# A change to a kernel

A Trainium2 kernel in raw Bass. Each change is traced through the code before it is run; then its result is given, and at the end why.

## The inputs

The reference program's inputs, by name, type and shape:

~~~text
x: float32 [128, 128, 256]
ctx_1024: float32 [128, 128, 256]
L0_attn_W_qkv: float32 [256, 768]
L0_attn_b_qkv: float32 [768]
L0_attn_W_proj: float32 [256, 256]
L0_attn_b_proj: float32 [256]
L0_xattn_Wi_w: float32 [8, 768]
L0_xattn_Wi_b: float32 [8]
L0_xattn_Wf_w: float32 [8, 768]
L0_xattn_Wf_b: float32 [8]
L0_xattn_gn_w: float32 [256]
L0_xattn_gn_b: float32 [256]
L0_ffn_W1: float32 [1024, 256]
L0_ffn_b1: float32 [1024]
L0_ffn_W2: float32 [256, 1024]
L0_ffn_b2: float32 [256]
L0_ffn_scale: float32 []
~~~

## The kernel

This version passes the check below. Parts that the changes do not touch are left out, as marked.

~~~python
from contextlib import ExitStack
import math
import numpy as np
import concourse.bass as bass
from concourse import mybir
F32 = mybir.dt.float32
BF16 = mybir.dt.bfloat16
F32R = mybir.dt.float32r
ACT = mybir.ActivationFunctionType
ALU = mybir.AluOpType
AX_X = mybir.AxisListType.X
P = 128
D = 256
S = 128
G = 4
# ... lines 16 to 21 stand in the diff
R = 4
CB = 4
U = D // CB
EPS = 1e-5
SCALE = (D // 16) ** -0.5
TAU = math.sqrt(HD)
# ... lines 28 to 34 left out
class Stage:
# ... lines 36 to 38 left out
    def on(self, it):
        return not isinstance(it, int) or self.first <= it <= self.last
class Counter:
    def __init__(self, handle, stage, per, base):
        self.h, self.stage, self.per, self.base = handle, stage, per, base
    def at(self, it, k):
        if isinstance(it, int) and it < self.stage.first:
            return self.base
        if isinstance(it, int) and it > self.stage.last:
            return self.base + self.stage.steps * self.per
        return it * self.per + (self.base + k - self.stage.first * self.per)
class Chain:
    def __init__(self, handle, per):
        self.h, self.per, self.total = handle, per, 0
    def start(self, it):
        self.it, self.k = it, 0
# ... lines 55 to 71 left out
def build(nc, x, ctx_in, W_qkv, b_qkv, W_proj, b_proj, Wi_w, Wi_b, Wf_w, Wf_b, gn_w, gn_b,
# ... lines 73 to 78 left out
    CROSS = Stage(1, NG)
    FFN = Stage(2, NG + 1)
    ctx = ExitStack()
    with ctx:
        def sb(name, shape, dt=F32):
            return ctx.enter_context(nc.sbuf_tensor(name, shape, dt))
# ... lines 85 to 87 left out
        def per_step(name, stage, per):
            c = Counter(sem(name), stage, per, 0 if stage is COMING else 1)
            if stage is not COMING:
                opened.append(c)
            return c
        def run(engine, step, chain=None):
# ... lines 94 to 112 left out
        WgT = sb("WgT", [P, 4, 32])
# ... lines 114 to 118 left out
        sel_g = sb("sel_g", [P, G, CB * R])
        bias_row = sb("bias_row", [P, 1])
        pick = sb("pick", [96, 32], BF16)
        ident_h = sb("ident_h", [P, P], BF16)
        later = sb("later", [P, P], BF16)
# ... lines 124 to 143 left out
        PT = sb("PT", [P, N])
        pxT = sb("pxT", [P, KD, N])
# ... lines 146 to 152 stand in the diff
        xg = sb("xg", [P, G, D])
        gate = sb("gate", [P, P])
# ... lines 155 to 161 left out
        parts = sb("parts", [99, 2, P], BF16)
        moving = sb("moving", [99, G * HEADS, P], BF16)
# ... lines 164 to 170 stand in the diff
        v32 = sb("v32", [P, G * HEADS])
        cden = sb("cden", [P, G * HEADS])
        harg = sb("harg", [P, G * HEADS])
        hrs0 = sb("hrs0", [P, G * HEADS])
        htmp = sb("htmp", [P, G * HEADS])
        hrs = sb("hrs", [P, G * HEADS])
# ... lines 177 to 182 left out
        Z = sb("Z", [P, KD, G, 32])
        tok = sb("tok", [P, S])
        Zo = sb("Zo", [P, KD, 32])
        E = sb("E", [P, 2, P])
        T = sb("T", [P, N])
        Ev = sb("Ev", [P, D])
# ... lines 189 to 199 left out
        def bank(name):
            return ctx.enter_context(nc.psum_tensor(name, [P, 512], F32))
        TAB = [bank("TA"), bank("TB")]
        UAB = [bank("UA"), bank("UB")]
        DD = bank("DD")
        QQ = bank("QQ")
        PV = bank("PV")
        GT = bank("GT")
        UP = UAB + [PV, TAB[1]]
        QKB = [TAB[0], QQ, GT, DD]
        DB = [DD, QQ]
# ... lines 211 to 213 left out
        w1n = [raw[:, 1024 * i:1024 * i + 1024].rearrange("p (q d) -> p q d", q=4) for i in range(2)]
        w2n = [raw[:, 2048 + 1024 * i:3072 + 1024 * i] for i in range(2)]
# ... lines 216 to 223 stand in the diff
        bp_b = sc[:, 0:D]
        RAWB = UAB + [PV, GT, DD, QQ] + UAB
# ... lines 226 to 239 left out
        blocks_loaded = per_step("blocks_loaded", SELF, HEADS * 16)
        e_loaded = per_step("e_loaded", CROSS, 16)
# ... lines 242 to 247 stand in the diff
        qT_mm = per_step("qT_mm", COMING, 2)
        gate_mm = per_step("gate_mm", CROSS, 1)
# ... lines 250 to 254 left out
        PT_mm = per_step("PT_mm", SELF, 1)
# ... lines 256 to 262 stand in the diff
        down_mm = per_step("down_mm", FFN, G)
# ... lines 264 to 272 left out
        QKs_ok = per_step("QKs_ok", CROSS, 8)
        h_ok = per_step("h_ok", FFN, KH)
        lnsig_ok = per_step("lnsig_ok", CROSS, 1)
        probs_ok = per_step("probs_ok", SELF, 1)
# ... lines 277 to 283 stand in the diff
        gT_ok = per_step("gT_ok", FFN, 1)
# ... lines 285 to 297 left out
        parts_ok = per_step("parts_ok", CROSS, 1)
# ... lines 299 to 305 stand in the diff
        x3_ok = per_step("x3_ok", CROSS, 1)
        ot_ok = per_step("ot_ok", FFN, G)
        xb_ok = per_step("xb_ok", SELF, 1)
        vc_ok = per_step("vc_ok", CROSS, 1)
# ... lines 310 to 317 left out
        row = lambda a: a.rearrange("(o n) -> o n", o=1).broadcast_to([P, a.shape[0]])
        def w1_turned(i):
            return RAWB[i][:, :].rearrange("p (r u c) -> p r u c", r=2, c=CB)
        def w1_parts(i):
            half = slice((i % 2) * 512, (i % 2) * 512 + 512)
            return [w[:, i // 2, half].rearrange("p (r c u) -> p r u c", r=2, c=CB) for w in (W1h, W1l)]
        block = ctx.enter_context(nc.Block())
        @block.sync
        def _(sp):
            def load(dst, src, signal=s_load):
                sp.dma_start(dst, src, allow_slow_non_contiguous=True).then_inc(signal, 16)
            sp.dma_start(xin[:, :, :], x_g[0]).then_inc(x_loaded.h, 16)
            load(wn, W_qkv.rearrange("(k p) e -> p k e", p=P), s_load_a)
            load(wp, W_proj.rearrange("(k p) o -> p k o", p=P), s_load_a)
# ... lines 332 to 338 left out
            for c in range(CB):
                load(b1c[64 * (c % 2):64 * (c % 2) + 64, c // 2:KH:2],
                     b1.rearrange("(r u c) -> u r c", r=R, c=CB)[:, :, c])
# ... lines 342 to 344 left out
            sp.wait_ge(s_zero, 1)
# ... lines 346 to 348 left out
            load(Ev[BIAS_ROW:BIAS_ROW + 1, :], b2.rearrange("(o n) -> o n", o=1), s_gbias)
            def e_rows(it):
                sp.wait_ge(up_mm.h, up_mm.at(it, KH))
                sp.wait_ge(xn_ok[2].h, xn_ok[2].at(it, 1))
                sp.dma_start(E[0::8, :, :], xn3[1:2 * R:2, :, :].rearrange("r b (j c) -> r b j c", j=2))\
                  .then_inc(e_loaded.h, 16)
            def t_rows(it):
                sp.wait_ge(t_ok.h, t_ok.at(it, 1))
                sp.wait_ge(up_mm.h, up_mm.at(it, 0))
                for b in range(G):
                    sp.dma_start(T[8 * b::32, b * S:(b + 1) * S], tok[32 * b:32 * b + R, :])\
                      .then_inc(t_loaded.h, 16)
            def ev_rows(it):
                sp.wait_ge(adapt_mm.h, adapt_mm.at(it, 0))
                for r in range(R):
                    for b in range(G):
                        sp.dma_start(Ev[8 * b + r::32, r * U:(r + 1) * U],
                                     xn3[9 + 2 * r:10 + 2 * r, b, :].rearrange("o (c u) -> o c u", c=CB))\
                          .then_inc(ev_loaded.h, 16)
            def step(it):
                if FFN.on(it):
                    t_rows(it)
# ... lines 371 to 376 stand in the diff
                if CROSS.on(it):
                    sp.wait_ge(parts_ok.h, parts_ok.at(it, 1))
                    for i in range(3):
                        sp.dma_start(moving[96 + i:97 + i, :, :], parts[32 * i:32 * i + 32, 1, :])\
                          .then_inc(moving_loaded.h, 16)
                if FFN.on(it):
                    ev_rows(it)
                if SELF.on(it):
                    sp.wait_ge(y_ok.h, y_ok.at(it, 1))
                    for h in range(HEADS):
                        sp.dma_start(ctx_blocks[32 * (h % 4):32 * (h % 4) + 32, h // 4, :, :],
                                     c_blocks[it][:, :, 32 * h:32 * h + 32]).then_inc(blocks_loaded.h, 16)
                if CROSS.on(it):
                    e_rows(it)
                if FFN.on(it):
                    sp.wait_ge(ot_ok.h, ot_ok.at(it, G))
                    sp.dma_start(o_g[it - 2], ot[:, :, :]).then_inc(stored.h, 16)
            run(sp, step)
            sp.wait_ge(x_loaded.h, x_loaded.at(LAST, 0))
            sp.wait_ge(e_loaded.h, e_loaded.at(LAST, 0))
            sp.wait_ge(ctx_loaded.h, ctx_loaded.at(LAST, 0))
            sp.wait_ge(stored.h, stored.at(LAST + 1, 0))
        @block.gpsimd
        def _(pool):
# ... lines 401 to 404 left out
            pool.memset(ident_h[:, :], 0.0)
            pool.memset(later[:, :], 0.0)
# ... lines 407 to 419 left out
            pool.affine_select(out=ident_h[:, :], in_=ident_h[:, :], compare_op=ALU.not_equal, fill=1.0,
                               base=0, pattern=[[-1, P]], channel_multiplier=1)
            pool.affine_select(out=later[:, :], in_=later[:, :], compare_op=ALU.is_ge, fill=-1e30,
                               base=0, pattern=[[1, P]], channel_multiplier=-1)
            v = centre[:, P:P + 4]
            pool.affine_select(out=v, in_=v, compare_op=ALU.not_equal, fill=1.0, base=1 - HD,
                               pattern=[[-HD, 4]], channel_multiplier=1)
            pool.memset(vc[:, :, HD - 1::HD], 1.0)
# ... lines 428 to 433 left out
                               base=-BIAS_ROW, pattern=[[-1, 1]], channel_multiplier=1)
# ... lines 435 to 441 stand in the diff
            def step(it):
                if CROSS.on(it):
# ... lines 444 to 447 left out
                    pool.tensor_tensor(xg[:, :, :], x2[:, :, :], gnb_b[:, :].unsqueeze(1).broadcast_to([P, G, D]),
                                       ALU.add).then_inc(xg_ok.h, 1)
                if SELF.on(it):
# ... lines 451 to 453 left out
                    pool.tensor_tensor(x2[:, :, :], xin[:, :, :], cvp[:, :].unsqueeze(1).broadcast_to([P, G, D]),
                                       ALU.add).then_inc(xb_ok.h, 1)
                if CROSS.on(it):
                    pool.wait_ge(ctx_loaded.h, ctx_loaded.at(it, 0))
                    pool.wait_ge(pv_mm.h, pv_mm.at(it, 0))
                    heads = ctxn[:, :, :].rearrange("p b (h d) -> p (b h) d", h=HEADS)
                    pool.tensor_tensor(vc[:, :, :].rearrange("p b (h d) -> p (b h) d", h=HEADS)[:, :, 0:HD - 1],
                                       heads[:, :, 0:HD - 1],
                                       heads[:, :, HD - 1:HD].broadcast_to([P, G * HEADS, HD - 1]),
                                       ALU.subtract).then_inc(vc_ok.h, 1)
                    for b in range(G):
                        pool.wait_ge(HT_ok.h, HT_ok.at(it, b + 1))
                        pool.tensor_tensor(Ng[:, b, :].rearrange("p (k n) -> p k n", k=2), HT[:, b % 2, :, 0:P],
                                           gnw_b[:, :].rearrange("p (k n) -> p k n", k=2), ALU.mult)\
# ... lines 468 to 470 left out
        def _(act):
            a = a_chain
            def ln_root(i, it):
                act.wait_ge(ve_ok[i].h, ve_ok[i].at(it, 1))
                a.link(act, act.activation(lv[i][:, :], ve[i][:, :], ACT.Ln))
                act.activation(rs0[i][:, :], lv[i][:, :], ACT.Exp, scale=-0.5).then_inc(rs0_ok[i].h, 1)
# ... lines 477 to 480 left out
            act.activation(rs0[0][:, :], lv[0][:, :], ACT.Exp, scale=-0.5).then_inc(rs0_ok[0].h, 1)
            def evac(it, mm, ok, banks, dst, free):
                for c in range(KD):
# ... lines 484 to 487 left out
                    act.activation(dst[:, c, :], banks[c][:, :], ACT.Copy).then_inc(ok.h, 1)
            def evac_xn1T(it):
                evac(it, xn1T_mm, xn1T_ok, TAB, xn1T, [score_mm])
            def evac_xn2T(it):
                for c in range(KD):
# ... lines 493 to 496 left out
                    act.activation(xn2T[:, c, :], DB[1 - c][:, :], ACT.Copy).then_inc(xn2T_ok.h, 1)
# ... lines 498 to 504 stand in the diff
            evac_qT(-1, 0)
            evac_qT(-1, 1)
            def step(it):
                a.start(it)
                if FFN.on(it):
                    for c in range(KD):
# ... lines 511 to 513 left out
                        act.activation(xn3T[:, c, :], (QQ, DD)[c][:, :], ACT.Copy).then_inc(xn3T_ok.h, 1)
                    for c in range(KD):
                        act.activation(xn3h[:, c, :], (QQ, DD)[c][:, :], ACT.Copy).then_inc(xn3h_ok.h, 1)
                if CROSS.on(it):
                    evac_xn2T(it)
                if FFN.on(it):
                    act.wait_ge(x3_ok.h, x3_ok.at(it, 0))
                    act.wait_ge(stored.h, stored.at(it, 0))
                    act.activation(ot[:, :, :], x3[:, :, :], ACT.Copy).then_inc(xf_ok.h, 1)
                if CROSS.on(it):
                    act.wait_ge(gate_ok.h, gate_ok.at(it, 1))
                    a.link(act, act.activation(gabs[:, :], gate[:, :], ACT.Abs))
                    a.link(act, act.activation(lsig[:, :], gabs[:, :], ACT.Exp, scale=-1.0))
                    act.activation(gabs[:, :], lsig[:, :], ACT.Ln, bias=1.0).then_inc(lnsig_ok.h, 1)
                if SELF.on(it):
                    act.wait_ge(score_mm.h, score_mm.at(it, 1))
                    act.wait_ge(rowterm_ok.h, rowterm_ok.at(it, 1))
                    for b in range(G):
                        ins = act.activation(sc[:, b * S:(b + 1) * S], TAB[0][:, b * S:(b + 1) * S], ACT.Identity,
                                             bias=rowterm[:, b:b + 1], scale=SCALE)
                    ins.then_inc(sc_ok.h, 1)
                if isinstance(it, int) and it == 0:
                    for i in range(4):
                        act.wait_ge(raw_mm, i + 1)
                        hi, _ = w1_parts(i)
                        act.activation(hi, w1_turned(i), ACT.Copy).then_inc(raw_hi, 1)
                if FFN.on(it):
                    act.preload_act_table(ACT.Gelu)
                def keep_qk(t):
                    act.wait_ge(qk_mm.h, qk_mm.at(it, t + 1))
# ... lines 544 to 551 stand in the diff
                        keep_qk(0)
                        keep_qk(1)
                    if FFN.on(it):
                        act.wait_ge(up_mm.h, up_mm.at(it, i + 1))
                        act.activation(hs_all[:, hc, :], UP[i % 4][:, :], ACT.Gelu, bias=b1c[:, hc:hc + 1])\
# ... lines 557 to 566 stand in the diff
                    act.wait_ge(ht_mm.h, ht_mm.at(it, max(b - 1, 0)))
                    act.activation(HS[:, b % 2, :], PB[b % 2][:, 0:D], ACT.Copy).then_inc(HS_ok.h, 1)
                def ht(b):
# ... lines 570 to 573 left out
                    act.activation(HT[:, b % 2, :, :].rearrange("p k n -> p (k n)"), PB[b % 2][:, 0:2 * (P + 4)], ACT.Copy).then_inc(HT_ok.h, 1)
# ... lines 575 to 577 left out
                def exps():
                    act.wait_ge(y_ok.h, y_ok.at(it, 1))
                    for b in range(G):
                        ins = act.activation(y[:, b * S:(b + 1) * S], y[:, b * S:(b + 1) * S], ACT.Exp,
                                             bias=nmx[:, b:b + 1], accum_out=psums[:, b:b + 1])
                    ins.then_inc(probs_ok.h, 1)
                def px_copy(m):
                    act.wait_ge(px_mm.h, px_mm.at(it, m + 1))
                    act.activation(pxT[:, m, :], TAB[m][:, :], ACT.Copy).then_inc(px_ok.h, 1)
                def PT_copy():
                    act.wait_ge(PT_mm.h, PT_mm.at(it, 1))
                    act.activation(PT[:, :], TAB[1][:, :], ACT.Copy).then_inc(PT_ok.h, 1)
                cross, own, coming = CROSS.on(it), SELF.on(it), COMING.on(it)
                if cross:
# ... lines 592 to 614 stand in the diff
                    ht(1)
                if own:
                    px_copy(1)
                if isinstance(it, int) and it == 0:
                    for i in range(4):
                        act.wait_ge(raw_mm, 5 + i)
                        act.activation(W2f[:, 2 * i:2 * i + 2, :],
# ... lines 622 to 630 stand in the diff
                    act.wait_ge(harg_ok.h, harg_ok.at(it, 1))
                    a.link(act, act.activation(htmp[:, :], harg[:, :], ACT.Ln))
                    act.activation(hrs0[:, :], htmp[:, :], ACT.Exp, scale=-0.5).then_inc(hrs0_ok.h, 1)
# ... lines 634 to 646 left out
        def _(dve):
            v = v_chain
            setup = [0]
            def done(ins):
                setup[0] += 1
                ins.then_inc(s_set_v, 1)
                dve.wait_ge(s_set_v, setup[0])
# ... lines 654 to 658 left out
            def ln_moments(i, link):
# ... lines 660 to 663 left out
                dve.tensor_scalar(mean[i][:, :], mean[i][:, :], 0.5, None, ALU.mult)
                dve.tensor_scalar(ve[i][:, :], ve[i][:, :], 1.0 / D, EPS, ALU.mult, ALU.add)
                link(dve.scalar_tensor_tensor(half_gap[i][:, :], half_gap[i][:, :], 0.25, half_gap[i][:, :],
                                              ALU.mult, ALU.mult))
# ... lines 668 to 673 left out
            def ln_apply(i, X, Xn):
                for b in range(G):
# ... lines 676 to 679 left out
                    ins = dve.tensor_scalar(dst, src, mean[i][:, b:b + 1], rs[i][:, b:b + 1], ALU.subtract, ALU.mult)
                ins.then_inc(xn_ok[i].h, 1)
            dve.wait_ge(x_loaded.h, 16)
            ln_stats(0, xin, done)
            dve.wait_ge(rs0_ok[0].h, 1)
            ln_scale(0, done)
            ln_apply(0, xin, xn1)
            dve.wait_ge(s_load_a, 16 * LOADS_A)
            done(dve.tensor_copy(bB, bcol[:, 2:6].rearrange("p (w k) -> p w k", w=2).unsqueeze(3)
                                 .broadcast_to([P, 2, KD, P])))
            done(dve.tensor_tensor(wgn[0:16, 0:D], wg3[:, D:2 * D], wg3[:, 2 * D:3 * D], ALU.add))
            n = 0
            for w in range(3):
                n += 1
                dve.wait_ge(s_set_pe, n)
                done(dve.tensor_copy(wT[:, w, :, :].rearrange("p k d -> p (k d)"), TAB[w % 2][:, :]))
            for k in range(KD):
                n += 1
                dve.wait_ge(s_set_pe, n)
                done(dve.tensor_copy(A_w[:, k, :], UAB[k][:, 0:D]))
            for k in range(KD):
                n += 1
                dve.wait_ge(s_set_pe, n)
                done(dve.tensor_copy(Wvp[:, k, :], UAB[k][:, 0:D]))
            n += 1
            dve.wait_ge(s_set_pe, n)
            done(dve.tensor_scalar(wrow[:, :], DD[:, 0:D], SCALE, None, ALU.mult))
            done(dve.tensor_tensor(cvp[:, :], DD[:, D:2 * D], bp_b, ALU.add))
            done(dve.tensor_copy(cq[:, :], QQ[:, 0:KD]))
            done(dve.tensor_scalar(c0[:, :], QQ[:, KD:KD + 1], SCALE, None, ALU.mult))
# ... lines 710 to 713 left out
            done(dve.tensor_reduce(own_g[:, :], sel_g[:, :, :], AX_X, ALU.add))
            done(dve.tensor_scalar(own_g[:, :], own_g[:, :], sc_b[:, 0:1], bias_row[:, 0:1], ALU.mult, ALU.add))
            dve.wait_ge(s_gbias, 16 * (2 * G + 1))
            done(dve.tensor_copy(WgT[:, :, 0:16], PV[:, 0:64].rearrange("p (k n) -> p k n", k=4)))
# ... lines 718 to 723 stand in the diff
            done(dve.tensor_scalar(last_dim[:, :], last_dim[:, :], -1.0, 1.0, ALU.mult, ALU.add))
            done(dve.tensor_tensor(centre[:, 0:P], centre[:, 0:P], ident[:, :], ALU.add))
            done(dve.tensor_scalar(centre[:, 0:P], centre[:, 0:P], last_dim[:, 0:1], None, ALU.mult))
            done(dve.tensor_copy(moving[0:96, :, :], pick[:, :].unsqueeze(2).broadcast_to([96, G * HEADS, P])))
            def row_terms(it, link):
                for b in range(G):
                    product = (sc, band_a)[b // 2][:, (b % 2) * D:(b % 2) * D + D]
                    ins = dve.tensor_tensor_reduce(product, xn1[:, b, :], wrow[:, :], 1.0, 0.0, ALU.mult, ALU.add,
# ... lines 732 to 734 left out
            assert setup[0] == SETUP_V, setup[0]
            def step(it):
                coming, own, cross, ffn = COMING.on(it), SELF.on(it), CROSS.on(it), FFN.on(it)
                v.start(it)
                link = lambda ins: v.link(dve, ins)
                if ffn:
                    dve.wait_ge(xn3T_ok.h, xn3T_ok.at(it, 2))
                    tokens = xn3T[:, :, :].rearrange("p k (b s) -> p k b s", b=G)
                    for k in range(KD):
                        ins = dve.tensor_scalar(Z[:, k, :, 0:R], tokens[:, k, :, 2:2 + 2 * R:2],
                                                sc_b[:, 0:1], None, ALU.mult)
                    ins.then_inc(z_ok.h, 1)
                    dve.wait_ge(gT_mm.h, gT_mm.at(it, 0))
                    dve.tensor_copy(Zo[:, :, :].rearrange("p k (b x) -> p k b x", b=G)[:, :, :, 0:R],
# ... lines 749 to 753 left out
                if ffn:
                    dve.wait_ge(gram_mm.h, gram_mm.at(it, 1))
                    dve.wait_ge(t_loaded.h, t_loaded.at(it, 0))
                    dve.tensor_copy(tok[:, :], GT[:, 0:S]).then_inc(t_ok.h, 1)
# ... lines 758 to 770 left out
                if cross:
# ... lines 772 to 779 left out
                    arg = v.mark(dve.tensor_tensor(em[0:32, :], am[:, 1, :], acs[:, P:2 * P], ALU.add))
                    neg = v.mark(dve.tensor_scalar(am[:, 1, :], am[:, 1, :], -1.0, None, ALU.mult))
                    dve.wait_ge(v.h, v.upto(arg))
                    dve.tensor_scalar(em[0:32, :], em[0:32, :], -25.0, None, ALU.max).then_inc(md_ok.h, 1)
                    dve.wait_ge(d_mm.h, d_mm.at(it, 0))
                    dve.wait_ge(v.h, v.upto(neg))
                    link(dve.tensor_copy(parts[0:32, :, :], am[:, :, :]))
                    link(dve.tensor_tensor(amr[:, :, :], am[:, :, :], parts[0:32, :, :], ALU.subtract))
                    link(dve.tensor_copy(am2[:, :, :], amr[:, :, :]))
                    dve.tensor_copy(parts[32:64, :, :], am2[:, :, :])
                    dve.tensor_tensor(parts[64:96, :, :], amr[:, :, :], am2[:, :, :], ALU.subtract)\
                       .then_inc(parts_ok.h, 1)
                if own:
# ... lines 793 to 799 left out
                    link(dve.scalar_tensor_tensor(band_a[:, :], band_b[:, :], 0.5, band_a[:, :], ALU.mult, ALU.add))
                    link(dve.scalar_tensor_tensor(y[:, :], band_a[:, :], 0.1, sc[:, :], ALU.max, ALU.mult))
                    link(dve.tensor_reduce(nmx[:, :], y[:, :].rearrange("p (b t) -> p b t", b=G), AX_X, ALU.max))
                    dve.tensor_scalar(nmx[:, :], nmx[:, :], -1.0, None, ALU.mult).then_inc(y_ok.h, 1)
# ... lines 804 to 813 left out
                def gT_copy():
                    dve.wait_ge(gT_mm.h, gT_mm.at(it, 1))
                    dve.wait_ge(adapt_mm.h, adapt_mm.at(it, 0))
                    dve.scalar_tensor_tensor(gT[:, :].rearrange("p (b s) -> p b s", b=G),
# ... lines 818 to 830 stand in the diff
                    dve.wait_ge(emT_ok.h, emT_ok.at(it, 1))
                    cd = cden[:, 8 * b:8 * b + 8].rearrange("p (e g) -> p e g", e=2)
                    sums = HT[:, b % 2, :, P:P + 4]
                    link(dve.scalar_tensor_tensor(cd, sums, -1.0,
                                                  emT[:, 8 * b:8 * b + 8].rearrange("p (e g) -> p e g", e=2),
                                                  ALU.mult, ALU.max))
                    dve.tensor_tensor(cd, cd, sums, ALU.max)
                    dve.wait_ge(sq_ok.h, sq_ok.at(it, b + 1))
                    dve.tensor_reduce(v32[:, 8 * b:8 * b + 8], sq[:, :].rearrange("p (h d) -> p h d", h=HEADS),
                                      AX_X, ALU.add).then_inc(hred_ok.h, 1)
                def add_x2(b):
# ... lines 842 to 844 left out
                    dve.scalar_tensor_tensor(x2[:, b, :], TAB[b // 2][:, (b % 2) * D:(b % 2) * D + D],
                                             rinv[:, b:b + 1], x2[:, b, :], ALU.mult, ALU.add).then_inc(x2_ok.h, 1)
# ... lines 847 to 850 left out
                if coming:
# ... lines 852 to 872 stand in the diff
                    head_sums(1)
                if own:
                    dve.wait_ge(blocks_loaded.h, blocks_loaded.at(it, HEADS * 16))
                    dve.wait_ge(qk_mm.h, qk_mm.at(it, 2))
                    dve.transpose(ctxT[:, :, :].rearrange("p k n -> p (k n)"),
                                  bands[:, :, :].rearrange("p k n -> p (k n)")).then_inc(ctxT_ok.h, 1)
# ... lines 879 to 886 stand in the diff
                    head_sums(2)
# ... lines 888 to 890 left out
                if cross:
# ... lines 892 to 894 left out
                    link(dve.scalar_tensor_tensor(cden[:, :], cden[:, :], EPS, cden[:, :], ALU.mult, ALU.mult))
                    dve.scalar_tensor_tensor(harg[:, :], v32[:, :], 1.0 / HD, cden[:, :], ALU.mult, ALU.add)\
# ... lines 897 to 900 left out
                if cross:
                    dve.wait_ge(hrs0_ok.h, hrs0_ok.at(it, 1))
                    link(dve.tensor_tensor(hrs[:, :], hrs0[:, :], hrs0[:, :], ALU.mult))
                    link(dve.tensor_tensor(hrs[:, :], hrs[:, :], harg[:, :], ALU.mult))
                    link(dve.tensor_scalar(hrs[:, :], hrs[:, :], -0.5, 1.5, ALU.mult, ALU.add))
                    link(dve.tensor_tensor(hrs[:, :], hrs[:, :], hrs0[:, :], ALU.mult))
                    dve.wait_ge(ng_ok.h, ng_ok.at(it, G))
                    heads = Ng[:, :, :].rearrange("p b (h d) -> p (b h) d", h=HEADS)
                    normed = v.mark(dve.tensor_tensor(heads, heads, hrs[:, :].unsqueeze(2).broadcast_to(
                        [P, G * HEADS, HD]), ALU.mult))
# ... lines 911 to 941 left out
        def _(pe):
# ... lines 943 to 1001 left out
            def turn_w1():
                pe.wait_ge(s_load, 16 * LOADS)
                pe.wait_ge(s_set_v, SETUP_V)
# ... lines 1005 to 1021 left out
            def step(it):
# ... lines 1023 to 1056 left out
                if ffn:
                    pe.wait_ge(z_ok.h, z_ok.at(it, 1))
                    for k in range(KD):
                        for b in range(G):
                            ins = pe.matmul(GT[32 * b:32 * b + 32, 0:S], Z[:, k, b, :],
                                            xn3T[:, k, b * S:(b + 1) * S], start=(k == 0), stop=(k == 1))
# ... lines 1063 to 1078 left out
                def up_adapter(j):
# ... lines 1080 to 1082 left out
                    for r in range(R):
                        pe.matmul(UP[r][:, :], E[32 * r:32 * r + 32, j, :], T[32 * r:32 * r + 32, :],
                                  start=False, stop=True).then_inc(up_mm.h, 1)
                def qk(t):
# ... lines 1087 to 1091 left out
                        pe.wait_ge(gate_ok.h, gate_ok.at(it, 1))
                    else:
# ... lines 1094 to 1104 stand in the diff
                for i in range(4):
# ... lines 1106 to 1120 left out
                def down(b):
# ... lines 1122 to 1125 left out
                    for i, k in enumerate(ORDER):
# ... lines 1127 to 1130 left out
                        ins = pe.matmul(OB[b][:, 0:D], hs_all[:, k, b * S:(b + 1) * S], W2f[:, k, :],
                                        start=(i == 0), stop=(i == KH - 1))
                    ins.then_inc(down_mm.h, 1)
                def low_rank():
                    pe.wait_ge(zo_ok.h, zo_ok.at(it, 1))
                    pe.wait_ge(QKs_ok.h, QKs_ok.at(it, 8))
                    pe.wait_ge(h_ok.h, h_ok.at(it, KH))
                    for k in range(KD):
                        for c in range(CB):
                            ins = pe.matmul(GT[32 * c:32 * c + 32, :], Zo[:, k, :], hs_all[:, KD * c + k, :],
                                            start=(k == 0), stop=(k == 1))
                    ins.then_inc(gT_mm.h, 1)
                def adapt(b):
                    if b == 0:
                        pe.wait_ge(gT_ok.h, gT_ok.at(it, 1))
# ... lines 1146 to 1176 stand in the diff
                    for k in range(2):
                        ins = pe.matmul(PB[b % 2][:, k * (P + 4):(k + 1) * (P + 4)], HS[:, b % 2, k * P:(k + 1) * P],
                                        centre[:, :], start=True, stop=True)
                    ins.then_inc(ht_mm.h, 1)
                def turn_em():
                    pe.wait_ge(em_ok.h, em_ok.at(it, 1))
                    pe.wait_ge(QKs_ok.h, QKs_ok.at(it, 8))
                    pe.wait_ge(gT_ok.h, gT_ok.at(it, 1))
                    pe.transpose(GT[:, 0:P], em[:, :], ident[:, :]).then_inc(em_mm.h, 1)
                def turn_probs():
                    pe.wait_ge(probs_ok.h, probs_ok.at(it, 1))
                    for b in range(G):
                        ins = pe.transpose(TAB[1][:, b * S:(b + 1) * S], y[:, b * S:(b + 1) * S], ident[:, :])
                    ins.then_inc(PT_mm.h, 1)
                def mix(m):
                    pe.wait_ge(PT_ok.h, PT_ok.at(it, 1))
                    for b in range(G):
                        ins = pe.matmul(TAB[m][:, b * S:(b + 1) * S], xn1[:, b, m * P:(m + 1) * P],
                                        PT[:, b * S:(b + 1) * S], start=True, stop=True)
                    ins.then_inc(px_mm.h, 1)
                def values(b):
                    pe.wait_ge(px_ok.h, px_ok.at(it, 2))
                    for k in range(KD):
                        ins = pe.matmul(TAB[b // 2][:, (b % 2) * D:(b % 2) * D + D], pxT[:, k, b * S:(b + 1) * S],
                                        Wvp[:, k, :], start=(k == 0), stop=(k == 1))
# ... lines 1202 to 1227 stand in the diff
                    turn_h(1)
# ... lines 1229 to 1237 stand in the diff
                    turn_h(2)
# ... lines 1239 to 1268 left out
            run(pe, step)
LOADS_A = 6
# ... lines 1271 to 1277 stand in the diff
    nc = bacc.Bacc("TRN2", target_bir_lowering=False, num_devices=1)
# ... lines 1279 to 1292 left out
~~~

## The check

Each version is built for the chip and then run in the instruction-level simulator with its race detector on. The run must end, and the outputs must be finite and agree with the reference within bounds. A version can fail by a data race, a semaphore race, a deadlock, NaN or inf, wrong values, a read of memory that it has not written, or a refusal by the build. The simulator fills memory that was never written with NaN and refuses most reads of bytes that still belong to an earlier tile.

## Change 1, to the kernel above

~~~diff
--- before.py
+++ after.py
@@ -16,6 +16,8 @@
 N = G * S
 KD = D // P
 HID = 1024
+H = S // 2
+CHUNKS = 3 * G // 2
 KH = HID // P
 HEADS = 8
 HD = D // HEADS
@@ -146,7 +148,8 @@
         x2 = sb("x2", [P, G, D])
         xn2 = sb("xn2", [P, G, D])
         xn2T = sb("xn2T", [P, KD, N])
-        QKs = sb("QKs", [P, G, HEADS, P])
+        QKs = sb("QKs", [P, G, 3 * CB, H])
+        vcs = sb("vcs", [P, G, 2, P])
         ctxn = sb("ctxn", [P, G, D])
         ctxT = sb("ctxT", [P, KD, N])
         vc = sb("vc", [P, G, D])
@@ -164,7 +167,7 @@
         em = sb("em", [P, P])
         emT = sb("emT", [P, 32])
         dx = [qT[:, i, :] for i in range(2)]
-        C = sb("C", [P, 2, HEADS, P])
+        C = sb("C", [P, 4, HEADS, H])
         HS = sb("HS", [P, 2, D])
         HT = sb("HT", [P, 2, 2, P + 4])
         sq = sb("sq", [P, D])
@@ -216,8 +219,9 @@
         stage = QKs[:, :, :, :].rearrange("p a b c -> p (a b c)")
         wn = stage[:, 0:1536].rearrange("p (k e) -> p k e", k=KD)
         wT = stage[:, 1536:3072].rearrange("p (w k d) -> p w k d", w=3, k=KD)
-        wp = stage[:, 3072:3584].rearrange("p (k o) -> p k o", k=KD)
-        bB = stage[:, 3584:4096].rearrange("p (w k n) -> p w k n", w=2, k=KD)
+        spare = C[:, :, :, :].rearrange("p a b c -> p (a b c)")
+        wp = spare[:, 0:512].rearrange("p (k o) -> p k o", k=KD)
+        bB = spare[:, 512:1024].rearrange("p (w k n) -> p w k n", w=2, k=KD)
         bcol = sb("bcol", [P, 6])
         wgn = Ng[:, 0:2, :].rearrange("p a b -> p (a b)")
         wg3 = xn2T[:, :, :].rearrange("p a b -> p (a b)")[0:16, 0:3 * D]
@@ -242,6 +246,7 @@
         ev_loaded = per_step("ev_loaded", FFN, R * G * 16)
         stored = per_step("stored", FFN, 16)
         t_loaded = per_step("t_loaded", FFN, G * 16)
+        vcs_loaded = per_step("vcs_loaded", CROSS, 2 * 16)
         moving_loaded = per_step("moving_loaded", CROSS, 3 * 16)
         xn1T_mm = per_step("xn1T_mm", COMING, 2)
         xn2T_mm = per_step("xn2T_mm", CROSS, 2)
@@ -256,7 +261,7 @@
         px_mm = per_step("px_mm", SELF, 2)
         wv_mm = per_step("wv_mm", SELF, 2)
         em_mm = per_step("em_mm", CROSS, 1)
-        d_mm = per_step("d_mm", CROSS, 2 * G)
+        d_mm = per_step("d_mm", CROSS, CHUNKS)
         qk_mm = per_step("qk_mm", CROSS, 2)
         pv_mm = per_step("pv_mm", CROSS, G)
         ht_mm = per_step("ht_mm", CROSS, G)
@@ -277,7 +282,7 @@
         PT_ok = per_step("PT_ok", SELF, 1)
         px_ok = per_step("px_ok", SELF, 2)
         em_ok = per_step("em_ok", CROSS, 1)
-        dexp_ok = per_step("dexp_ok", CROSS, 2 * G)
+        dexp_ok = per_step("dexp_ok", CROSS, CHUNKS)
         HS_ok = per_step("HS_ok", CROSS, G)
         HT_ok = per_step("HT_ok", CROSS, G)
         sq_ok = per_step("sq_ok", CROSS, G)
@@ -299,7 +304,7 @@
         md_ok = per_step("md_ok", CROSS, 1)
         emT_ok = per_step("emT_ok", CROSS, 1)
         zo_ok = per_step("zo_ok", FFN, 1)
-        c_ok = per_step("c_ok", CROSS, 2 * G)
+        c_ok = per_step("c_ok", CROSS, CHUNKS)
         x2_ok = per_step("x2_ok", SELF, G)
         hred_ok = per_step("hred_ok", CROSS, G)
         harg_ok = per_step("harg_ok", CROSS, 1)
@@ -371,6 +376,11 @@
                 if COMING.on(it):
                     sp.wait_ge(xb_ok.h, xb_ok.at(it, 1))
                     sp.dma_start(xin[:, :, :], x_g[it + 1]).then_inc(x_loaded.h, 16)
+                if CROSS.on(it):
+                    sp.wait_ge(vc_ok.h, vc_ok.at(it, 1))
+                    for f in range(2):
+                        sp.dma_start(vcs[H * f:H * f + H, :, f, :], vc[0:H, :, P * f:P * f + P])\
+                          .then_inc(vcs_loaded.h, 16)
                 if SELF.on(it):
                     sp.wait_ge(vc_ok.h, vc_ok.at(it, 1))
                     sp.dma_start(ctxn[:, :, :], c_g[it]).then_inc(ctx_loaded.h, 16)
@@ -435,7 +445,7 @@
             v = sel_g[:, :, :].rearrange("p b (c r) -> p b c r", c=CB)
             pool.affine_select(out=v, in_=v, compare_op=ALU.not_equal, fill=1.0, base=0,
                                pattern=[[-8, G], [-32, CB], [-1, R]], channel_multiplier=1)
-            for t in (WgT, Z, Zo, E, T, Ev, em):
+            for t in (WgT, Z, Zo, E, T, Ev, em, vcs):
                 pool.memset(t[tuple([slice(None)] * len(t.shape))], 0.0)
             pool.memset(gbias[:, :], 0.0).then_inc(s_zero, 1)
             pool.wait_ge(s_set_v, V_BIAS)
@@ -498,7 +508,7 @@
             def evac_qT(it, m):
                 act.wait_ge(qT_mm.h, qT_mm.at(it, m + 1))
                 act.wait_ge(score_mm.h, score_mm.at(it, 1))
-                act.wait_ge(c_ok.h, c_ok.at(it, 2 * G))
+                act.wait_ge(c_ok.h, c_ok.at(it, CHUNKS))
                 act.activation(qT[:, m, :], TAB[m][:, :], ACT.Identity, bias=cq[:, m:m + 1]).then_inc(qT_ok.h, 1)
             evac_xn1T(-1)
             act.wait_ge(s_set_v, V_BIAS)
@@ -544,8 +554,8 @@
                     if t == 0:
                         act.wait_ge(c_ok.h, c_ok.at(it, 0))
                     for r in range(4):
-                        act.activation(QKs[:, 2 * t:2 * t + 2, r::4, :],
-                                       QKB[r][:, :].rearrange("p (b f i) -> p b f i", b=2, f=2), ACT.Copy)\
+                        act.activation(QKs[:, 2 * t:2 * t + 2, r::CB, :],
+                                       QKB[r][:, 0:6 * H].rearrange("p (b f i) -> p b f i", b=2, f=3), ACT.Copy)\
                             .then_inc(QKs_ok.h, 1)
                 for i, hc in enumerate(ORDER):
                     if i == 4 and CROSS.on(it):
@@ -557,10 +567,10 @@
                             .then_inc(h_ok.h, 1)
                 if FFN.on(it) and CROSS.on(it):
                     act.preload_act_table_set(EXP_SET)
-                def dexp(b, hf):
-                    act.wait_ge(d_mm.h, d_mm.at(it, 2 * b + hf + 1))
-                    act.wait_ge(c_ok.h, c_ok.at(it, max(2 * b + hf - 1, 0)))
-                    act.activation(dx[hf], DB[hf][:, :], ACT.Exp)\
+                def dexp(k):
+                    act.wait_ge(d_mm.h, d_mm.at(it, k + 1))
+                    act.wait_ge(c_ok.h, c_ok.at(it, max(k - 1, 0)))
+                    act.activation(dx[k % 2], DB[k % 2][:, :], ACT.Exp)\
                         .then_inc(dexp_ok.h, 1)
                 def hs(b):
                     act.wait_ge(pv_mm.h, pv_mm.at(it, b + 1))
@@ -592,23 +602,22 @@
                     act.wait_ge(md_ok.h, md_ok.at(it, 1))
                     act.activation(em[0:32, :], em[0:32, :], ACT.Exp, scale=-1.0, bias=lntau[0:32, :])\
                         .then_inc(em_ok.h, 1)
-                    dexp(0, 0)
-                    dexp(0, 1)
+                    dexp(0)
+                    dexp(1)
                 if coming:
                     ln_root(0, it)
                 if own:
                     exps()
                 if cross:
-                    dexp(1, 0)
+                    dexp(2)
                     hs(0)
-                    dexp(1, 1)
+                    dexp(3)
                     ht(0)
                 if own:
                     PT_copy()
                 if cross:
-                    dexp(2, 0)
                     hs(1)
-                    dexp(2, 1)
+                    dexp(4)
                 if own:
                     px_copy(0)
                 if cross:
@@ -622,9 +631,8 @@
                                        RAWB[4 + i][:, :].rearrange("p (k o) -> p k o", k=2), ACT.Copy)\
                             .then_inc(raw_hi, 1)
                 if cross:
-                    dexp(3, 0)
                     hs(2)
-                    dexp(3, 1)
+                    dexp(5)
                     ht(2)
                     hs(3)
                     ht(3)
@@ -718,6 +726,7 @@
             done(dve.tensor_copy(pick[32:64, :], pick[0:32, :]))
             done(dve.tensor_copy(pick[64:96, :], pick[0:32, :]))
             done(dve.memset(parts[96:99, 0, :], 1.0))
+            done(dve.tensor_copy(later[H:P, 0:H], later[0:H, 0:H]))
             for q in range(4):
                 done(dve.memset(centre[HD * q:HD * q + HD, HD * q:HD * q + HD], -1.0 / HD))
             done(dve.tensor_reduce(last_dim[:, :], centre[:, P:P + 4], AX_X, ALU.add))
@@ -818,13 +827,20 @@
                                              GT[:, :].rearrange("p (b s) -> p b s", b=G), bias_row[:, 0:1],
                                              own_g[:, :].unsqueeze(2).broadcast_to([P, G, S]),
                                              ALU.add, ALU.mult).then_inc(gT_ok.h, 1)
-                def weigh_qk(b, hf):
-                    k = 2 * b + hf
+                def weigh_qk(k):
+                    t, j = k // 3, k % 3
                     dve.wait_ge(dexp_ok.h, dexp_ok.at(it, k + 1))
-                    dve.wait_ge(QKs_ok.h, QKs_ok.at(it, 4 * (b // 2) + 4))
+                    dve.wait_ge(QKs_ok.h, QKs_ok.at(it, 4 * t + 4))
+                    if j == 1:
+                        dve.tensor_tensor(C[:, 2 + t, :, :].rearrange("p (b r) i -> p b (r i)", b=2),
+                                          dx[k % 2].rearrange("p (b x) -> p b x", b=2),
+                                          QKs[:, 2 * t:2 * t + 2, HEADS:HEADS + CB, :].rearrange("p b r i -> p b (r i)"),
+                                          ALU.mult).then_inc(c_ok.h, 1)
+                        return
+                    b = 2 * t + j // 2
                     dve.wait_ge(pv_mm.h, pv_mm.at(it, max(b - 1, 0)))
-                    dve.tensor_tensor(C[:, b % 2, 4 * hf:4 * hf + 4, :].rearrange("p h i -> p (h i)"), dx[hf],
-                                      QKs[:, b, 4 * hf:4 * hf + 4, :].rearrange("p h i -> p (h i)"), ALU.mult)\
+                    dve.tensor_tensor(C[:, b % 2, :, :].rearrange("p h i -> p (h i)"), dx[k % 2],
+                                      QKs[:, b, 0:HEADS, :].rearrange("p h i -> p (h i)"), ALU.mult)\
                         .then_inc(c_ok.h, 1)
                 def head_sums(b):
                     dve.wait_ge(HT_ok.h, HT_ok.at(it, b + 1))
@@ -852,21 +868,20 @@
                     dve.wait_ge(x_loaded.h, x_loaded.at(it, 16))
                     ln_stats(0, xin, link)
                 if cross:
-                    weigh_qk(0, 0)
-                    weigh_qk(0, 1)
+                    weigh_qk(0)
+                    weigh_qk(1)
                 if ffn:
                     gT_copy()
                 if coming:
                     dve.wait_ge(rs0_ok[0].h, rs0_ok[0].at(it, 1))
                     ln_scale(0, link)
                 if cross:
-                    weigh_qk(1, 0)
-                    weigh_qk(1, 1)
+                    weigh_qk(2)
+                    weigh_qk(3)
                     dve.wait_ge(em_mm.h, em_mm.at(it, 1))
                     dve.tensor_copy(emT[:, :], GT[:, 0:32]).then_inc(emT_ok.h, 1)
                     head_sums(0)
-                    weigh_qk(2, 0)
-                    weigh_qk(2, 1)
+                    weigh_qk(4)
                 if ffn:
                     o_out(0)
                 if cross:
@@ -879,8 +894,7 @@
                     dve.wait_ge(probs_ok.h, probs_ok.at(it, 1))
                     link(dve.reciprocal(rinv[:, :], psums[:, :]))
                 if cross:
-                    weigh_qk(3, 0)
-                    weigh_qk(3, 1)
+                    weigh_qk(5)
                 if coming:
                     apply0()
                 if cross:
@@ -1094,11 +1108,17 @@
                         pe.wait_ge(QKs_ok.h, QKs_ok.at(it, 4))
                     for b in range(2):
                         tok = slice((2 * t + b) * S, (2 * t + b + 1) * S)
+                        early, late = slice(tok.start, tok.start + H), slice(tok.start + H, tok.stop)
                         for f in range(2):
                             for r in range(4):
                                 lane = slice(32 * r, 32 * r + 32)
-                                ins = pe.matmul(QKB[r][:, (2 * b + f) * P:(2 * b + f + 1) * P],
-                                                ctxT[lane, f, tok], xn2T[lane, f, tok], start=True, stop=True)
+                                pe.matmul(QKB[r][:, (3 * b + f) * H:(3 * b + f + 1) * H],
+                                          ctxT[lane, f, tok], xn2T[lane, f, late], start=True, stop=True)
+                        for f in range(2):
+                            for r in range(4):
+                                lane = slice(32 * r, 32 * r + 32)
+                                ins = pe.matmul(QKB[r][H * f:H * f + H, (3 * b + 2) * H:(3 * b + 3) * H],
+                                                ctxT[lane, f, early], xn2T[lane, f, early], start=True, stop=True)
                     ins.then_inc(qk_mm.h, 1)
                 if cross:
                     turn_xn2(it)
@@ -1146,31 +1166,45 @@
                         pe.wait_ge(ev_loaded.h, ev_loaded.at(it, R * G * 16))
                     pe.matmul(OB[b][:, 0:D], gT[:, b * S:(b + 1) * S], Ev[:, :], start=False, stop=True,
                               skip_group_check=True).then_inc(adapt_mm.h, 1)
-                def decay(b, hf):
-                    k = 2 * b + hf
+                def decay(k):
+                    t, j = k // 3, k % 3
                     pe.wait_ge(dexp_ok.h, dexp_ok.at(it, max(k - 1, 0)))
                     if k == 0:
                         pe.wait_ge(QKs_ok.h, QKs_ok.at(it, 8))
                         pe.wait_ge(parts_ok.h, parts_ok.at(it, 1))
                         pe.wait_ge(moving_loaded.h, moving_loaded.at(it, 3 * 16))
-                    h0 = HEADS * b + 4 * hf
-                    pe.matmul(DB[hf][:, :], parts[:, 0, :], moving[:, h0:h0 + 4, :],
-                              start=True, stop=True)
-                    ins = pe.matmul(DB[hf][:, :], ident_h[:, :], later[:, :].unsqueeze(1).broadcast_to([P, 4, P]),
+                    bank = DB[k % 2]
+                    if j == 1:
+                        heads = moving[:, 2 * t * HEADS:(2 * t + 2) * HEADS, 0:H].rearrange(
+                            "p (b f r) i -> p f b r i", b=2, f=2)
+                        for f in range(2):
+                            pe.matmul(bank[H * f:H * f + H, :], parts[:, 0, 0:H], heads[:, f, :, :, :],
+                                      start=True, stop=True)
+                    else:
+                        b = 2 * t + j // 2
+                        pe.matmul(bank[:, :], parts[:, 0, :], moving[:, HEADS * b:HEADS * b + HEADS, H:P],
+                                  start=True, stop=True)
+                    mask = later[:, 0:H] if j == 1 else later[:, H:P]
+                    ins = pe.matmul(bank[:, :], ident_h[:, :], mask.unsqueeze(1).broadcast_to([P, HEADS, H]),
                                     start=False, stop=True, skip_group_check=True)
                     ins.then_inc(d_mm.h, 1)
                 def pv(b):
                     pe.wait_ge(HT_ok.h, HT_ok.at(it, max(b - 1, 0)))
-                    pe.wait_ge(c_ok.h, c_ok.at(it, 2 * b + 2))
+                    pe.wait_ge(c_ok.h, c_ok.at(it, 3 * (b // 2) + 2 + b % 2))
                     if b == 0:
                         pe.wait_ge(vc_ok.h, vc_ok.at(it, 1))
+                        pe.wait_ge(vcs_loaded.h, vcs_loaded.at(it, 2 * 16))
                     elif b == 1:
                         pe.wait_ge(h_ok.h, h_ok.at(it, 6))
                     bank = PB[b % 2]
                     for h in range(HEADS):
                         q = 32 * (h % 4)
-                        ins = pe.matmul(bank[q:q + 32, (h // 4) * P:(h // 4 + 1) * P], vc[:, b, HD * h:HD * h + HD],
-                                        C[:, b % 2, h, :], start=True, stop=True)
+                        pe.matmul(bank[q:q + 32, (h // 4) * P + H:(h // 4 + 1) * P], vc[:, b, HD * h:HD * h + HD],
+                                  C[:, b % 2, h, :], start=True, stop=True)
+                    for f in range(2):
+                        for r in range(4):
+                            ins = pe.matmul(bank[HD * r:HD * r + HD, f * P:f * P + H], vcs[:, b, f, HD * r:HD * r + HD],
+                                            C[:, 2 + b // 2, 4 * (b % 2) + r, :], start=True, stop=True)
                     ins.then_inc(pv_mm.h, 1)
                 def turn_h(b):
                     pe.wait_ge(HS_ok.h, HS_ok.at(it, b + 1))
@@ -1202,26 +1236,25 @@
                     if b % 2 == 1:
                         ins.then_inc(wv_mm.h, 1)
                 if cross:
-                    decay(0, 0)
-                    decay(0, 1)
+                    decay(0)
+                    decay(1)
                 if ffn:
                     down(0)
                     low_rank()
                 if cross:
-                    decay(1, 0)
+                    decay(2)
                     pv(0)
-                    decay(1, 1)
+                    decay(3)
                     turn_em()
                 if own:
                     turn_probs()
                 if cross:
                     turn_h(0)
-                    decay(2, 0)
                 if ffn:
                     adapt(0)
                 if cross:
                     pv(1)
-                    decay(2, 1)
+                    decay(4)
                 if own:
                     mix(0)
                 if cross:
@@ -1229,9 +1262,8 @@
                 if own:
                     mix(1)
                 if cross:
-                    decay(3, 0)
                     pv(2)
-                    decay(3, 1)
+                    decay(5)
                 if own:
                     values(0)
                 if cross:
@@ -1271,7 +1303,7 @@
 LOADS = 2 * KD + CB + 3
 V_WT = 7 + 2 + 1
 V_BIAS = V_WT + 2 + 2 + 2 + 4
-SETUP_V = V_BIAS + 2 + 1 + 2 + 1 + 8 + 1
+SETUP_V = V_BIAS + 2 + 1 + 1 + 2 + 1 + 8 + 1
 def kernel(**inputs):
     import concourse.bacc as bacc
     from concourse.bass_utils import run_bass_kernel_spmd
~~~

### Trace

1. Hunks in order.
 - Constants: H = 64, CHUNKS = 6.
 - `QKs` becomes [P,4,12,64]; `vcs` [P,4,2,128] is new; `C` becomes [P,4,8,64].
 - `wp`, `bB` move from the tail of `stage` into `C`.
 - `vcs_loaded` is new; `d_mm`, `dexp_ok`, `c_ok` drop from 8 to 6 per step.
 - SP gains two DMAs `vc` -> `vcs`; Pool's memset list gains `vcs`.
 - `evac_qT`, `keep_qk`, `dexp` and the ACT order change.
 - DVE gains a `later` copy; `weigh_qk` and its order change.
 - PE `qk`, `decay`, `pv` and their order change; `SETUP_V` gains 1.

2. Space, floats per partition. `QKs` 4096 -> 3072, `C` 2048 -> 2048, `vcs` +1024. Net zero. `stage` now holds 3072: `wn` ends at 1536 and `wT` at 3072, so both fit. `spare` has 2048; `wp` and `bB` end at 1024. `C` is first written by `weigh_qk` at step 1, behind `d_mm` from PE, whose queue ran the setup first. The definition of `raw` is left out, so whether it touches these buffers cannot be read.

3. Setup count. One `done(...)` is added after the V_BIAS part and `SETUP_V` gains one `+ 1`, so the assert holds and V_BIAS keeps its place. `later` keeps 0 where i >= p and -1e30 elsewhere. The copy puts the triangle of rows 0..63, columns 0..63 into rows 64..127 of the same columns. Columns 64..127 are untouched. Source and destination do not overlap, and it is a one-input copy. Is `later` ready by then? Pool writes it before `sel_g`, which DVE already reads earlier in `own_g`; the wait itself is among left-out lines. PE reads `later` only after `parts_ok`, which DVE raises after `done` waited on the copy.

4. `qk(t)`. Each bank gets, per b, late f=0 at block 3b, late f=1 at 3b+1, early at 3b+2, in 64-column blocks. For b=1 the last block ends at 384 = 6*H. Late: K=32, M=128, N=64. Early: M=64 at partitions 64f, N=64. Output start 0 or 64 with 64 columns matches a column tile at 0/64. Could different row tiles share a bank, which the Trainium skill's PSUM page names as a collision? Bank `QKB[r]` receives only lane r, so no. `start=True` clears written-bits of the bank for the touched quadrants but not data, and no later matmul accumulates on these blocks. All 384 columns are written on 128 partitions: early f=0 covers 0..63, f=1 covers 64..127.

5. `keep_qk`. `r::CB` over 12 gives r, r+4, r+8, i.e. three blocks, shape [P,2,3,64] on both sides. Entries 0..7 are 4f+r late; 8+r holds early, folded by f on partitions. The next step's overwrite waits `c_ok.at(it, 0)`, all six weighs of the previous step.

6. `decay(k)`. k=0: b=0; k=1: early t=0; k=2: b=1; k=3: b=2; k=4: early t=1; k=5: b=3. Late: rhs [99,8,64] = 512 columns, queries 64..127, mask `later[:, H:P]`. Early: `moving` heads 16t..16t+15, queries 0..63, split (b f r) with h = 4f+r; each f yields [99,2,4,64] = 512 columns in order b, r, i into partitions 64f. That is three free dims, with K=99 on both sides. Does the mask matmul accumulate everywhere? f=0 sets bits in quadrants 0,1 and f=1 in 2,3, over all 512 columns; f=1's `start` clears only quadrants 2,3. So `start=False` over 128 partitions adds everywhere. The folded mask gives each half its triangle.

7. Rings. `decay(k)` waits k-1 dexps, so index k-2 has left bank k%2. `dexp(k)` waits c_ok k-1, so weigh k-2 has left `dx[k%2]`. For k=5: `dexp_ok` 4, `c_ok` 4. `d_mm` counts six and `dexp` waits k+1. All three agree. `evac_qT` waits six; at it=-1 `at` returns the base.

8. `weigh_qk`. Early: dx column b*256 + r*64 + i matches `QKs[:, 2t+b, 8+r, i]`; it lands in `C[:, 2+t, 4b+r, i]`. There is no `pv_mm` wait on this arm: can it overwrite a `C[:, 2+t]` still being read? It follows this step's `d_mm`, and PE issues `decay(0)` after the previous step's `pv(3)`. The tensor engine page says matmuls start and complete in program order, so those reads are over. Late: k=3 waits `pv_mm` 1 and k=5 waits 2, freeing slots 0 and 1.

9. `pv(b)`. Waits are 2, 3, 5, 6: b=0 needs k=0,1; b=1 needs k=2; b=2 needs k=3,4; b=3 needs k=5. Correct. Late writes columns f*128+64..f*128+127. Early writes f*128..f*128+63 at partitions 32r, from `vcs[:, b, f, 32r..]` and `C[:, 2+b//2, 4*(b%2)+r, :]`. The K=128 sum mixes both f halves of C, and `vcs` must be zero in the other half. Only blocks (half f, index f) are loaded; the rest is the Pool memset, so the product selects f. C is finite there: the exponent is masked or an ordinary pair, and QKs is written.

10. `vcs` data and order. DMA f copies `vc[0:64, :, 128f:128f+128]` to partitions 64f..64f+63, shape [64,4,128] on each side. The ones columns of `vc` travel too. SP passed `s_zero` after the memset. Each pair raises 32 and `pv(0)` waits `2 * 16`, the full count. Overwrite next step: SP waits `vc_ok.at(it, 1)`, which follows Pool's `pv_mm.at(it, 0)`, so old reads are done. Pool's rewrite of `vc` has the same wait, and that `pv` had waited for `vcs_loaded`, so the DMA's reads are done.

11. Does the new SP wait close a cycle? In a middle step SP already waited `vc_ok` in the SELF block, immediately after. At it=NG only CROSS needs it. The printed waits on `vc` are `ctx_loaded.at(it, 0)` and `pv_mm.at(it, 0)`, both previous-step work. `parts_ok` and the moving DMAs come later and `vc` does not need them.

12. Engine orders by hand.
 - PE: d0 d1 low_rank d2 pv0 d3 turn_em turn_probs turn_h0 adapt0 pv1 d4 mix0 turn_h1 mix1 pv2 d5.
 - ACT: x0 x1 exps x2 hs0 x3 ht0 PT_copy hs1 x4 px0 ht1 px1 hs2 x5 ht2.
 - DVE: w0 w1 gT w2 w3 emT sums0 w4 sums1 w5.

 pv0 needs w1; hs0 needs pv0; d3 needs x1; x3 needs d3 and w1; w3 needs x3 and pv0. turn_em needs gT, before w2 on DVE. ht0 needs turn_h0, which needs hs0. pv1 needs w2; d4 needs x2; w4 follows sums0, which needs ht0 and emT. pv2 needs w4; mix0 needs PT_copy, issued before hs1. x5 follows hs2, needs d5 and w3; w5 needs x5. No back edge is visible.

13. Left-out lines may name the shrunken counters; nothing printed still uses `2 * G` for them.

14. Weighing: shapes, packing, counts and ring reuse agree, and no fault was met. The riskiest new access is the early `pv` product over folded C; the `vcs` memset plus `pe.wait_ge(vcs_loaded.h, vcs_loaded.at(it, 2 * 16))` close it. The residual doubt is unseen aliases of `QKs` or `C`. The forecast is a pass.

Verdict before the run: it passes the check (chance of passing: 83 in 100).

### Result

The version passed the check. It also gave the right result on a Trainium2 chip.

## Why change 1 passed

A near version failed with a data race:

~~~text
PsumBankConflict: PSUM bank conflict (core 0): PE WRITE(PV) and the earlier PE WRITE(PV) both use PSUM bank 6, partitions 0-31, and nothing orders them: the earlier instruction is PE instruction #265 and engine PE is only synchronized with PE instructions through #254. PSUM collision: two Tensor Engine matmuls from different row tiles (stationary operands at SBUF partitions 0 and 64, tiling mode 64x32) write the same PSUM bank quadrant (partitions 0-31 and 0-31) without ordering. The PE array runs different row tiles of one tiling mode concurrently; on trn2 this is NRT error 1004 (PSUM_COLLISION) at 4 or more fp32 columns per matmul and silently wrong sums at 1-2 columns.
[cut]
~~~

From that version to this one (the hunks that bear on the fault; 2 others are left out):

~~~diff
--- before.py
+++ after.py
@@ -150,5 +150,5 @@
         xn2T = sb("xn2T", [P, KD, N])
         QKs = sb("QKs", [P, G, 3 * CB, H])
-        vcs = sb("vcs", [P, G, P])
+        vcs = sb("vcs", [P, G, 2, P])
         ctxn = sb("ctxn", [P, G, D])
         ctxT = sb("ctxT", [P, KD, N])
@@ -379,5 +379,7 @@
                 if CROSS.on(it):
                     sp.wait_ge(vc_ok.h, vc_ok.at(it, 1))
-                    sp.dma_start(vcs[H:P, :, :], vc[0:H, :, P:2 * P]).then_inc(vcs_loaded.h, 16)
+                    for f in range(2):
+                        sp.dma_start(vcs[H * f:H * f + H, :, f, :], vc[0:H, :, P * f:P * f + P])\
+                          .then_inc(vcs_loaded.h, 16)
                 if SELF.on(it):
                     sp.wait_ge(vc_ok.h, vc_ok.at(it, 1))
@@ -444,5 +446,5 @@
             pool.affine_select(out=v, in_=v, compare_op=ALU.not_equal, fill=1.0, base=0,
                                pattern=[[-8, G], [-32, CB], [-1, R]], channel_multiplier=1)
-            for t in (WgT, Z, Zo, E, T, Ev, em):
+            for t in (WgT, Z, Zo, E, T, Ev, em, vcs):
                 pool.memset(t[tuple([slice(None)] * len(t.shape))], 0.0)
             pool.memset(gbias[:, :], 0.0).then_inc(s_zero, 1)
@@ -1200,10 +1202,8 @@
                         pe.matmul(bank[q:q + 32, (h // 4) * P + H:(h // 4 + 1) * P], vc[:, b, HD * h:HD * h + HD],
                                   C[:, b % 2, h, :], start=True, stop=True)
-                    for r in range(4):
-                        for f in range(2):
-                            half = slice(H * f, H * f + H)
-                            weights = vc[half, b, HD * r:HD * r + HD] if f == 0 else vcs[half, b, HD * r:HD * r + HD]
-                            ins = pe.matmul(bank[HD * r:HD * r + HD, f * P:f * P + H], weights,
-                                            C[half, 2 + b // 2, 4 * (b % 2) + r, :], start=True, stop=True)
+                    for f in range(2):
+                        for r in range(4):
+                            ins = pe.matmul(bank[HD * r:HD * r + HD, f * P:f * P + H], vcs[:, b, f, HD * r:HD * r + HD],
+                                            C[:, 2 + b // 2, 4 * (b % 2) + r, :], start=True, stop=True)
                     ins.then_inc(pv_mm.h, 1)
                 def turn_h(b):
~~~

The place most likely to break is the early half of `pv`. There the two head groups f sit on partitions 0 to 63 and 64 to 127 of `C[:, 2 + b // 2, ...]`, and both write the same 32 output partitions of one bank.

The near version sliced both operands with `half`, giving K=64 stationaries at partitions 0 and 64. Its f=0 and f=1 matmuls for one r then wrote 64 columns each into one bank and quadrant. The message says just that: row tiles 0 and 64, mode 64x32, PV, partitions 0-31. The pair is likely r=0 with f=0 and f=1; the message does not print the b.

The rule, from the message and the PSUM page of the Trainium skill, is that different row tiles of one tiling mode may not write one bank quadrant unordered. PE issue order does not help.

Here `vcs[:, b, f, HD * r:HD * r + HD]` against the full `C[:, 2 + b // 2, 4 * (b % 2) + r, :]` makes every early matmul K=128, so there is a single row tile. The full sum stays right because the Pool memset zeroes `vcs` and the DMA fills only `vcs[H * f:H * f + H, :, f, :]`, so the other group's rows meet zeros. The near version was not run on a chip.

The trace in hindsight. The forecast was right. Step 9 decided it: it found K=128 and the zero half of `vcs` that selects f. Step 4 asked the row-tile question for `qk` and closed it, since `QKB[r]` receives only lane r. Step 9 did not ask it for `pv`, where it mattered most; its K=128 closes that risk without saying so. Step 12's order stands on recount, and the run settles its deadlock question. Step 2's doubt over `raw` and step 14's over aliases of `QKs` or `C` rested on left-out lines; the pass shows no fault there.

To carry over. When a change splits a matmul's contraction into partial-K pieces at different start partitions, list each piece's row tile against the PSUM bank and quadrant it writes. A full-K matmul with zeroed stationary rows avoids the collision, if the zero rows are written first and the moving rows they meet are finite.
